# A change to a kernel

A Trainium2 kernel in Tile for eight cores. Each change is traced through the code before it is run; then its result is given, and at the end why.

## The inputs

From the reference program:

~~~python
kernel_name = 'mk_decoder_postln_d1_seqx_r8_688a04'
~~~

The reference program's inputs, by name, type and shape, before any split over the cores:

~~~text
x: bfloat16 [64, 64, 256]
ctx_2048: bfloat16 [64, 64, 256]
L0_attn_qn_g: bfloat16 [256]
L0_attn_qn_b: bfloat16 [256]
L0_attn_kvn_g: bfloat16 [256]
L0_attn_kvn_b: bfloat16 [256]
L0_attn_Wq: bfloat16 [256, 256]
L0_attn_bq: bfloat16 [256]
L0_attn_Wkv: bfloat16 [256, 512]
L0_attn_bkv: bfloat16 [512]
L0_attn_Wo: bfloat16 [256, 256]
L0_attn_bo: bfloat16 [256]
L0_attn_ln_g: bfloat16 [16]
L0_attn_ln_b: bfloat16 [16]
L0_xattn_w_in: bfloat16 [192, 64]
L0_xattn_b_in: bfloat16 [192]
L0_xattn_w_out: bfloat16 [64, 64]
L0_xattn_b_out: bfloat16 [64]
L0_xattn_w_ct: bfloat16 [64, 64]
L0_xattn_b_ct: bfloat16 [64]
L0_ffn_w_gate_up: bfloat16 [2048, 256]
L0_ffn_w_proj: bfloat16 [256, 1024]
~~~

## The kernel

This version passes the check below. Parts that the changes do not touch are left out, as marked.

~~~python
from contextlib import ExitStack
import ml_dtypes
import numpy as np
import concourse.bass as bass
import concourse.tile as tile
from concourse import mybir
ACT = mybir.ActivationFunctionType
ALU = mybir.AluOpType
AX = mybir.AxisListType
BF = mybir.dt.bfloat16
F32 = mybir.dt.float32
N_CORES = 8
def input_shard_spec():
    mesh = ("core_a", "core_b", "hbm")
    return {
        "x": (mesh, None, None),
        "ctx_2048": (mesh, None, None),
        "L0_ffn_w_gate_up": (mesh, None),
        "L0_ffn_w_proj": (None, mesh),
    }
def _consts():
    f = np.arange(128)
# ... lines 23 to 30 left out
    same = (f[:, None] // 16 == f[None, :] // 16).astype(np.float64)
# ... lines 32 to 52 left out
    on = np.ones((128, 64))
# ... lines 54 to 82 left out
    bf = np.concatenate(mats, axis=1).astype(ml_dtypes.bfloat16)
    return f32, bf, cg, cols
def kernel(tc, ins, outs):
    nc = tc.nc
# ... lines 87 to 90 left out
    cg_d = nc.inline_tensor(cg_np, name="cguard")
    with (
        tc.sbuf_pool(name="cst", bufs=1) as cp,
        tc.sbuf_pool(name="wk", bufs=2) as wk,
        tc.sbuf_pool(name="sm", bufs=4) as sm,
        tc.psum_pool(name="ps", bufs=2) as psS,
        tc.psum_pool(name="pg", bufs=1) as psG,
        tc.psum_pool(name="po", bufs=1) as psO,
        tc.psum_pool(name="pm", bufs=2) as psM,
        nc.allow_low_precision(reason="bf16 operands with fp32 accumulation"),
    ):
        def S():
            return psS.tile([128, 1024], F32, name="S", tag="S")
        def G():
            return psG.tile([128, 512], F32, name="G", tag="G")
        def O():
            return psO.tile([128, 512], F32, name="O", tag="O")
        def M(shape, dt=F32):
            return psM.tile(shape, dt, name="M", tag="M")
        onesf = cp.tile([128, 256], BF, name="ones")
        nc.vector.memset(onesf[:], 1.0)
        brow = cp.tile([128, 640], BF, name="brow")
        nc.vector.memset(brow[:].bitcast(F32), 0.0)
        r_bo = cp.tile([128, 256], BF, name="r_bo")
        nc.vector.memset(r_bo[:].bitcast(F32), 0.0)
        ones = onesf
        onec = cp.tile([128, 1], BF, name="onec")
        nc.vector.memset(onec[:], 1.0)
        epsc = cp.tile([128, 1], F32, name="epsc")
        nc.vector.memset(epsc[:], 1e-5)
        nhalf = cp.tile([128, 4], F32, name="nhalf")
        nc.vector.memset(nhalf[:], -0.5)
        dma = nc.sync.dma_start
        one = lambda ap: ap.rearrange("(o n) -> o n", o=1)
        xt = cp.tile([128, 4, 256], BF, name="xt")
        xv = ins["x"].rearrange("(t b) s d -> (b s) t d", b=2)
        dma(out=xt[:, 0:2, :], in_=xv[:, 0:2, :])
        cb = cp.tile([128, cb_np.shape[1]], BF, name="cb")
        c1 = cols["ident"][1]
        c2 = cols["sel"][0]
        dma(out=cb[:, 0:c1], in_=cb_d[:, 0:c1])
        vec = cp.tile([14, 128], BF, name="vec")
        nc.scalar.preload_act_table_set("natural_log_exp_and_others")
        for i, nm in enumerate(["qn_g", "qn_b", "kvn_g", "kvn_b"]):
            eng = nc.scalar if i < 2 else nc.sync
            eng.dma_start(out=vec[2 * i:2 * i + 2, :], in_=ins["L0_attn_" + nm].rearrange("(c p) -> c p", c=2))
        nc.gpsimd.dma_start(out=vec[8:10, :], in_=ins["L0_attn_bq"].rearrange("(c p) -> c p", c=2))
        nc.gpsimd.dma_start(out=vec[10:14, :], in_=ins["L0_attn_bkv"].rearrange("(c p) -> c p", c=4))
        wkv = cp.tile([128, 2, 512], BF, name="wkv")
        dma(out=wkv[:], in_=ins["L0_attn_Wkv"].rearrange("(c p) n -> p c n", c=2))
        wq = cp.tile([128, 2, 256], BF, name="wq")
        dma(out=wq[:], in_=ins["L0_attn_Wq"].rearrange("(c p) n -> p c n", c=2))
        dma(out=cb[:, c1:c2], in_=cb_d[:, c1:c2])
        gb16 = cp.tile([16, 2], BF, name="gb16")
        nc.gpsimd.dma_start(out=gb16[:, 0:1], in_=ins["L0_attn_ln_g"].rearrange("(n o) -> n o", o=1))
        nc.gpsimd.dma_start(out=gb16[:, 1:2], in_=ins["L0_attn_ln_b"].rearrange("(n o) -> n o", o=1))
        cf = cp.tile([128, cf_np.shape[1]], F32, name="cf")
        dma(out=cf[:], in_=cf_d[:, :])
        dma(out=cb[:, c2:], in_=cb_d[:, c2:])
        dma(out=xt[:, 2:4, :], in_=xv[:, 2:4, :])
        bdn = cp.tile([64, 5, 64], BF, name="bdn")
# ... lines 152 to 158 left out
        wo = cp.tile([128, 2, 256], BF, name="wo")
        dma(out=wo[:], in_=ins["L0_attn_Wo"].rearrange("(c p) n -> p c n", c=2))
        wsh = cp.tile([128, 768], BF, name="wsh")
# ... lines 162 to 165 left out
        enc = cp.tile([128, 4, 256], BF, name="enc")
        dma(out=enc[:], in_=ins["ctx_2048"].rearrange("(t b) s d -> (b s) t d", b=2))
        C = lambda nm: cb[:, cols[nm][0]:cols[nm][1]]
# ... lines 169 to 182 left out
        r_bout = cp.tile([128, 128], BF, name="r_bout")
        nc.vector.memset(r_bout[:].bitcast(F32), 0.0)
        bx = cp.tile([128, 5, 2, 64], BF, name="bx")
        binq, bink, binv, bout, bctr = (bx[:, i].rearrange("p u f -> p (u f)") for i in range(5))
        def ln_stats(src_list, tag):
            n = len(src_list)
            st = sm.tile([128, n, 6], F32, name="st" + tag, tag="st" + tag)
            mv = sm.tile([128, n, 2], F32, name="mv" + tag, tag="mv" + tag)
            for i, s in enumerate(src_list):
                nc.vector.bn_stats(out=st[:, i, :], in_=s)
            for i, s in enumerate(src_list):
                nc.vector.bn_aggr(out=mv[:, i, :], in_=st[:, i, :])
            return mv
        def rstd_pool(var, n, eps, tag):
            ve = sm.tile([128, n], F32, name="ve" + tag, tag="ve" + tag)
            nc.gpsimd.tensor_scalar(out=ve[:], in0=var, scalar1=eps, scalar2=1.0, op0=ALU.add, op1=ALU.mult)
            rs = sm.tile([128, n], F32, name="rs" + tag, tag="rs" + tag)
            nc.gpsimd.tensor_tensor(out=rs[:], in0=ve[:], in1=nhalf[:, 0:n], op=ALU.pow)
            return rs
        def rstd_act(var, n, tag):
            ve = sm.tile([128, n], F32, name="ve" + tag, tag="ve" + tag)
            nc.scalar.activation(out=ve[:], in_=var, func=ACT.Ln, bias=epsc[:, 0:1])
            rs = sm.tile([128, n], F32, name="rs" + tag, tag="rs" + tag)
            nc.scalar.activation(out=rs[:], in_=ve[:], func=ACT.Exp, scale=-0.5)
            return rs
        def ln_apply(dst, src, tag, act=False):
            mv = ln_stats([src], tag)
            rs = rstd_act(mv[:, :, 1], 1, tag) if act else rstd_pool(mv[:, :, 1], 1, 1e-5, tag)
            return nc.vector.tensor_scalar(out=dst, in0=src, scalar1=mv[:, 0, 0:1], scalar2=rs[:, 0:1],
                                           op0=ALU.subtract, op1=ALU.mult)
        vself, vx = [], []
        for i in range(2):
            v = cp.tile([128, 2, 16, 32], BF, name=f"vself{i}")
            vself.append(v)
            v = cp.tile([128, 4, 16, 32], BF, name=f"vx{i}")
            vx.append(v)
        for v in (vself[0], vself[1], vx[0], vx[1]):
            nc.gpsimd.memset(v[:].bitcast(F32), 0.0)
        xn = cp.tile([128, 4, 256], BF, name="xn")
        x1 = cp.tile([128, 4, 256], BF, name="x1")
        x2 = cp.tile([128, 4, 256], BF, name="x2")
        vecT = cp.tile([128, 14], F32, name="vecT")
        vecb = cp.tile([128, 14], BF, name="vecb")
        gpar = cp.tile([128, 2, 2], F32, name="gpar")
        bdt = cp.tile([128, 5, 128], BF, name="bdt")
        nc.gpsimd.memset(bdt[:].bitcast(F32), 0.0)
        wqs = cp.tile([128, 2, 256], BF, name="wqs")
        wkvs = cp.tile([128, 2, 512], BF, name="wkvs")
        marks = {}
        wrm = psO.tile([128, 512], F32, name="O", tag="O")
        def warm(rhs, n):
            w = int(rhs.shape[-1])
            for _ in range(n):
                nc.tensor.matmul(wrm[:, 0:w], lhsT=onesf[:, 0:128], rhs=rhs, start=True, stop=True)
        def setup_vec():
            pv = M([128, 14], BF)
            nc.tensor.transpose(pv[:], vec[:], ident[0:14, 0:14])
            nc.vector.tensor_copy(out=vecT[:], in_=pv[:])
            nc.vector.tensor_copy(out=vecb[:], in_=pv[:])
            for c in range(2):
                nc.vector.tensor_scalar(out=wkvs[:, c, :], in0=wkv[:, c, :], scalar1=vecT[:, 4 + c:5 + c], scalar2=None,
                                        op0=ALU.mult)
            for c in range(2):
                nc.vector.tensor_scalar(out=wqs[:, c, :], in0=wq[:, c, :], scalar1=vecT[:, c:c + 1], scalar2=None,
                                        op0=ALU.mult)
        bcol = cp.tile([128, 6], BF, name="bcol")
        def setup_bias():
            pr = M([128, 6])
            nc.tensor.matmul(pr[:], lhsT=ident, rhs=vecb[:, 8:14], start=True, stop=False, skip_group_check=True)
            for j in (2, 3, 4, 5, 0, 1):
                w, v, fs = (wq, 2, 128 * j) if j < 2 else (wkv, 6, 128 * j - 256)
                for c in range(2):
                    nc.tensor.matmul(pr[:, j:j + 1], lhsT=w[:, c, fs:fs + 128], rhs=vecb[:, v + c:v + c + 1], start=False,
                                     stop=(j == 1 and c == 1), skip_group_check=True)
            nc.vector.tensor_copy(out=bcol[:], in_=pr[:])
        def setup_bo():
            pr = M([128, 256])
            for c in range(2):
                nc.tensor.matmul(pr[0:1, :], lhsT=bcol[:, 4 + c:5 + c], rhs=wo[:, c, :], start=(c == 0), stop=False)
            nc.tensor.matmul(pr[0:1, :], lhsT=onec[:], rhs=brow[:, 384:640], start=False, stop=True)
            nc.scalar.copy(out=r_bo[0:1, :], in_=pr[0:1, :])
        def setup_gb():
            pg = M([128, 2])
            nc.tensor.matmul(pg[:], lhsT=rep[0:16, :], rhs=gb16[:], start=True, stop=True)
            gbv = cp.tile([128, 2], F32, name="gbv")
            nc.vector.tensor_copy(out=gbv[:], in_=pg[:])
            g2b = cp.tile([128, 2], F32, name="g2b")
            nc.vector.tensor_scalar(out=g2b[:], in0=gbv[:], scalar1=gbv[:, 0:1], scalar2=None, op0=ALU.mult)
            for p in range(2):
                nc.vector.tensor_scalar(out=gpar[:, p, :], in0=g2b[:], scalar1=parm[:, p:p + 1], scalar2=None, op0=ALU.mult)
        state = {}
        chk = cp.tile([128, 8], F32, name="chk")
        cgt = cp.tile([128, 1152], BF, name="cgt")
        def check(c, z, rz):
            junk = wk.tile([128, 256], BF, name="junk")
            nc.vector.scalar_tensor_tensor(out=junk[:], in0=z, scalar=1.0, in1=rz, op0=ALU.mult, op1=ALU.mult,
                                           accum_out=chk[:, c:c + 1])
        wall = cp.tile([128, 8, 768], BF, name="wall")
        def weights():
            w3 = wsh[:].rearrange("p (g e) -> p g e", e=64)
            gs = cp.tile([128, 12], F32, name="gs")
# ... lines 284 to 286 left out
            gsb = cp.tile([128, 12], BF, name="gsb")
            nc.vector.tensor_scalar(out=gsb[:], in0=gs[:], scalar1=1.0 / 64.0, scalar2=None, op0=ALU.mult)
            nc.vector.tensor_scalar(out=gsb[:], in0=gsb[:], scalar1=1e-8, scalar2=None, op0=ALU.max)
            gt = cp.tile([128, 2, 12], F32, name="gt")
# ... lines 291 to 293 left out
            qa = cp.tile([128, 12, 64], BF, name="qa")
            qb = cp.tile([128, 12, 64], BF, name="qb")
            state["w"] = (w3, gt, gsb, qa, qb)
        def weights_q(e):
            w3, gt, gsb, qa, qb = state["w"]
            if True:
                g_ = slice(4 * e, 4 * e + 4)
                bc4 = lambda ap: ap[:, g_].rearrange("p (g o) -> p g o", o=1).broadcast_to([128, 4, 64])
                nc.vector.tensor_tensor(out=qa[:, g_], in0=w3[:, g_], in1=bc4(gt[:, 0, :]), op=ALU.is_gt)
                nc.vector.tensor_tensor(out=qb[:, g_], in0=w3[:, g_], in1=bc4(gt[:, 1, :]), op=ALU.is_lt)
                nc.gpsimd.tensor_tensor(out=qa[:, g_], in0=qa[:, g_], in1=qb[:, g_], op=ALU.subtract)
                nc.gpsimd.tensor_tensor(out=qa[:, g_], in0=qa[:, g_], in1=bc4(gsb[:]), op=ALU.mult)
            state["qf"] = qa[:].rearrange("p g e -> p (g e)")
        def weights_send():
# ... lines 308 to 315 left out
            wmine = cp.tile([128, 768], BF, name="wmine")
            nc.scalar.copy(out=wmine[:], in_=pw[:])
            with tc.collective(replica_groups=[list(range(8))], shared_outs=[wall[:]], sems=1) as cc:
                (recv,) = cc.sems
                cc.remote_dma_broadcast_einops(wall[:], wmine[:], remote_sem=recv, repeat="R p f -> S p R f")
                cc.wait_inc(recv, 16, acquire=[wall[:]])
        def setup_x():
            pb = M([128, 5, 64])
            for j in range(5):
                for u in range(2):
                    if j < 4:
                        nc.tensor.matmul(pb[64 * u:64 * u + 64, j, :], lhsT=bdn[:, j, :], rhs=ident[0:64, 0:64],
                                         start=True, stop=True)
                    else:
                        nc.tensor.matmul(pb[64 * u:64 * u + 64, j, :], lhsT=ident[0:64, 0:64], rhs=bdn[:, j, :],
                                         start=True, stop=True)
# ... lines 332 to 334 left out
            for u in range(2):
                nc.gpsimd.tensor_copy(out=bx[:, :, u, :], in_=brow[:, 0:320].rearrange("p (j f) -> p j f", j=5))
        def setup_bout():
            pv_ = M([128, 1])
            nc.tensor.matmul(pv_[:], lhsT=binv, rhs=onec[:], start=True, stop=True)
            bvc = cp.tile([128, 1], BF, name="bvc")
            nc.vector.tensor_copy(out=bvc[:], in_=pv_[:])
            pb2 = M([128, 128])
            nc.tensor.matmul(pb2[0:1, :], lhsT=bvc[:], rhs=bdt[:, 3, :], start=True, stop=False)
            nc.tensor.matmul(pb2[0:1, :], lhsT=onec[:], rhs=bout, start=False, stop=True)
            nc.vector.tensor_copy(out=r_bout[0:1, :], in_=pb2[0:1, :])
        def softmax_rows(sc, n, w, mul, neg, scale):
            v = lambda tl: tl[:].rearrange("p (h k) -> p h k", k=w)
            b = lambda st: st[:].rearrange("p (h o) -> p h o", o=1).broadcast_to([128, n, w])
            s_ = wk.tile([128, 1024], F32, name="gs_", bufs=1)
            mx = sm.tile([128, n], F32, name=f"gm{n}")
            pb = wk.tile([128, 1024], BF, name="gp_", bufs=1)
# ... lines 352 to 354 left out
            nc.vector.tensor_reduce(out=mx[:], in_=v(s_), axis=AX.X, op=ALU.max)
            nc.vector.tensor_tensor(out=v(s_), in0=v(s_), in1=b(mx), op=ALU.subtract)
            nc.scalar.activation(out=s_[:], in_=s_[:], func=ACT.Exp, scale=scale)
            nc.vector.tensor_reduce(out=mx[:], in_=v(s_), axis=AX.X, op=ALU.add)
            nc.vector.reciprocal(out=mx[:], in_=mx[:])
            nc.vector.tensor_tensor(out=v(pb), in0=v(s_), in1=b(mx), op=ALU.mult)
            return pb
        def self_scores_safe(P, qk, qm):
            cq = lambda o: cgt[:, o:o + 64].rearrange("p (o k) -> p o k", o=1).broadcast_to([128, 8, 64])
            def part(rp):
# ... lines 365 to 374 left out
                both = wk.tile([128, 512], F32, name="gboth")
                nc.vector.tensor_copy(out=both[:].rearrange("p (r n) -> p r n", r=2),
                                      in_=sc[:].rearrange("p (r n) -> p r n", r=2)[:, :, 0:256])
                return (lambda tl: tl[:, 512 * rp:512 * rp + 512].rearrange("p (h k) -> p h k", k=64),
                        both[:].rearrange("p (h k) -> p h k", k=64))
            pb = softmax_rows([part(0), part(1)], 16, 64, cq(0), cq(576), 0.25)
# ... lines 381 to 387 left out
        def x_score_safe(t, k):
# ... lines 389 to 407 left out
            P = wk.tile([128, 2, 320], BF, name="Px", tag="Px", bufs=10)
            nc.vector.tensor_copy(out=P[:], in_=st[:].rearrange("p (g n) -> p g n", g=2)[:, :, 0:320])
            Ps[k] = P
        def self_gen(t, safe=False):
            def bank():
                if t > 0 or safe:
                    return G()[:]
                return S()[:, 0:512]
            mv = ln_stats([xt[:, t, :]], "0")
            rs = rstd_act(mv[:, :, 1], 1, "0") if t < 2 else rstd_pool(mv[:, :, 1], 1, 1e-5, "0")
            nc.vector.tensor_scalar(out=xn[:, t, :], in0=xt[:, t, :], scalar1=mv[:, 0, 0:1],
                                    scalar2=rs[:, 0:1], op0=ALU.subtract, op1=ALU.mult)
            yield
            pt = M([128, 2, 128], BF)
            for c in range(2):
                nc.tensor.transpose(pt[:, c, :], xn[:, t, c * 128:(c + 1) * 128], ident)
            xT = wk.tile([128, 2, 128], BF, name="xT")
            (nc.scalar.copy if t < 2 else nc.vector.tensor_copy)(out=xT[:], in_=pt[:])
            msq = sm.tile([128, 1], F32, name="msq")
            nc.vector.scalar_tensor_tensor(out=msq[:], in0=mv[:, :, 0], scalar=mv[:, 0, 0:1], in1=mv[:, :, 1], op0=ALU.mult,
                                           op1=ALU.add)
            nc.vector.tensor_scalar(out=msq[:], in0=msq[:], scalar1=1e-24, scalar2=6.4e6, op0=ALU.max, op1=ALU.mult)
            erc = sm.tile([128, 1], BF, name="erc")
# ... lines 431 to 434 left out
            for j in (2, 3, 0, 1):
                w, fs = (wqs, 128 * j) if j < 2 else (wkvs, 128 * j - 256)
                for c in range(2):
                    nc.tensor.matmul(p4[:, j, :], lhsT=w[:, c, fs:fs + 128], rhs=xT[:, c, :], start=(j == 2 and c == 0),
                                     stop=False, skip_group_check=True)
            nc.tensor.matmul(p4, lhsT=ident, rhs=bcol[:, 0:4].rearrange("p (j o) -> p j o", o=1).broadcast_to([128, 4, 128]),
                             start=False, stop=True, skip_group_check=True)
            qb_ = wk.tile([128, 512], BF, name="qb_")
            nc.scalar.copy(out=qb_[:], in_=p)
            rc = wk.tile([128, 512], BF, name="rc")
            rsn = wk.tile([128, 512], BF, name="rsn")
# ... lines 446 to 454 left out
            for u in range(2):
                ps_ = slice(64 * u, 64 * u + 64)
                dst = vs[ps_, u].rearrange("p h c -> p (h c)").rearrange("p (n c) -> p n c", c=64)
                f = dst[:, :, 0:16]
                dst = bass.AP(f.tensor, f.offset, [list(f.ap[0]), [64, 8], [48, 2], [1, 16]])
                nc.scalar.copy(out=dst, in_=pvv[ps_].rearrange("p (n a d) -> p n a d", a=2, d=16))
            yield
            cps = bank()
            nc.tensor.matmul(cps, lhsT=mT, rhs=rc[:], start=True, stop=False)
            nc.tensor.matmul(cps, lhsT=mswT, rhs=rsn[:], start=False, stop=True)
            csb = wk.tile([128, 4, 128], BF, name="csb")
            csq = wk.tile([128, 4, 128], BF, name="csq")
# ... lines 467 to 474 left out
            lnv = sm.tile([128, 128], F32, name="lnv")
            nc.scalar.activation(out=lnv[:], in_=pvar[:], func=ACT.Ln)
            rst = sm.tile([128, 128], BF, name="rst")
            nc.scalar.activation(out=rst[:], in_=lnv[:], func=ACT.Exp, scale=-0.5)
            yield
            qk = wk.tile([128, 4, 128], BF, name="qk")
            qm = wk.tile([128, 2, 2, 128], BF, name="qm")
# ... lines 482 to 490 left out
            P = wk.tile([128, 4, 256], BF, name="P")
            if safe:
                self_scores_safe(P, qk, qm)
            for rp in range(0 if safe else 2):
                sc = S()
                for r in range(2):
# ... lines 497 to 499 left out
                for j in range(2):
                    for r in range(2):
                        rr = slice(64 * rp + 32 * r, 64 * rp + 32 * r + 32)
                        for b in range(2):
                            ts = slice(64 * b, 64 * b + 64)
                            nc.tensor.matmul(sc[64 * b:64 * b + 64, 512 * r + 128 * j:512 * r + 128 * j + 128],
                                             lhsT=qk[rr, 2 + j, ts], rhs=qm[rr, j, :, ts], start=False, stop=True,
                                             skip_group_check=True)
                pp = P[:, 2 * rp:2 * rp + 2, :]
                marks[t, "mask"] = nc.scalar.activation(out=pp, in_=sc[:].rearrange("p (r n) -> p r n", r=2)[:, :, 0:256], func=ACT.Exp, scale=0.25)
            yield
            P6 = P[:].rearrange("p r (j a q) -> p r j a q", j=2, a=2)
# ... lines 512 to 514 left out
            for b in range(2):
                for a in range(2):
                    for r in range(4):
                        nc.tensor.matmul(z4[32 * r:32 * r + 32, :, b, :], lhsT=osel[:, b, a, :],
                                         rhs=P6[:, r, :, a, :], start=(a == 0 and b == 0),
                                         stop=False, skip_group_check=True)
            for j in range(2):
                for b in range(2):
                    for a in range(2):
                        for r in range(4):
                            nc.tensor.matmul(o4[32 * r:32 * r + 32, j, b, :], lhsT=vs[:, b, 8 * j + 2 * r + a, :],
                                             rhs=P6[:, r, j, a, :], start=False, stop=(a == 1 and j == 1 and b == 1),
                                             skip_group_check=True)
            lnz = wk.tile([128, 256], F32, name="lnz")
            nc.scalar.activation(out=lnz[:], in_=zo[:, 256:512], func=ACT.Ln)
            rz = wk.tile([128, 256], F32, name="rz")
            nc.scalar.activation(out=rz[:], in_=lnz[:], func=ACT.Exp, scale=-1.0)
            aT = wk.tile([128, 2, 128], BF, name="aT")
            nc.vector.tensor_tensor(out=aT[:].rearrange("p j n -> p (j n)"), in0=zo[:, 0:256], in1=rz[:], op=ALU.mult)
            if not safe:
                check(t, zo[:, 256:512], rz[:])
            yield
            po = M([128, 256])
            nc.tensor.matmul(po[:], lhsT=ident, rhs=xt[:, t, :], start=True, stop=False)
            nc.tensor.matmul(po[:], lhsT=ones[:, 0:128], rhs=r_bo[:], start=False, stop=False)
            for c in range(2):
                nc.tensor.matmul(po[:], lhsT=aT[:, c, :], rhs=wo[:, c, :], start=False, stop=(c == 1))
            marks[t] = ln_apply(x1[:, t, :], po[:], "1", act=True)
            yield
        def x_prep(t):
            xx = x1[:, t, :]
            pqk = M([128, 2, 256])
            for j, b in enumerate((binq, bink)):
                nc.tensor.matmul(pqk[:, j, :], lhsT=bdt[:, j, :], rhs=xx, start=True, stop=False)
                nc.tensor.matmul(pqk[:, j, :], lhsT=b, rhs=ones[:], start=False, stop=True)
            qks = wk.tile([128, 2, 256], BF, name="qks")
            nc.scalar.copy(out=qks[:], in_=pqk[:])
            qm = wk.tile([128, 4, 256], BF, name="xqm")
            for i in range(4):
                if i < 3 or t == 0:
                    nc.vector.tensor_scalar(out=qm[:, i, :], in0=qks[:, 0, :], scalar1=quadm[:, i:i + 1], scalar2=None,
                                            op0=ALU.mult)
                else:
                    nc.gpsimd.tensor_scalar(out=qm[:, i, :], in0=qks[:, 0, :], scalar1=quadm[:, i:i + 1], scalar2=1.0,
                                            op0=ALU.mult, op1=ALU.mult)
            pvv = M([128, 2, 128])
            for c in range(2):
                nc.tensor.matmul(pvv[:, c, :], lhsT=xx[:, 128 * c:128 * c + 128], rhs=bdt[:, 2, :], start=True, stop=True)
            vs = vx[t % 2]
            fl = vs[:].rearrange("p c h k -> p (c h k)").rearrange("p (g k) -> p g k", k=128)
            src = pvv[:].rearrange("p c (g i d) -> p (c g) i d", i=4, d=8)
            def put(p0, p1, g0, s0, n):
                f = fl[p0:p1, g0:g0 + n]
                dst = bass.AP(f.tensor, f.offset, [list(f.ap[0]), [128, n], [40, 4], [1, 8]])
                nc.scalar.copy(out=dst, in_=src[p0:p1, s0:s0 + n])
            put(0, 128, 0, 0, 8)
            put(0, 64, 8, 4, 4)
            put(64, 128, 12, 0, 4)
            state[t] = (qks, qm, vs, [None] * 8)
        def x_score(t, k):
            qks, qm, vs, Ps = state[t]
            i, n = k // 2, k % 2
            sc = S()
            pe = k in (0, 4)
            if pe:
                for qd in range(2):
                    nc.tensor.matmul(sc[:, 512 * qd:512 * qd + 320], lhsT=ident, rhs=bandb, start=True, stop=False,
                                     skip_group_check=True)
            kw = dict(start=not pe, stop=True, skip_group_check=True)
            for qd in range(2):
                rr = slice(64 * n + 32 * qd, 64 * n + 32 * qd + 32)
                b = 512 * qd
                kb = lambda k_: qks[rr, 1, 64 * k_:64 * k_ + 64]
                nc.tensor.matmul(sc[0:64, b + 128:b + 320], lhsT=kb(2), rhs=qm[rr, i, 64:256], **kw)
                nc.tensor.matmul(sc[64:128, b:b + 192], lhsT=kb(1), rhs=qm[rr, i, 0:192], **kw)
                nc.tensor.matmul(sc[0:64, b:b + 128], lhsT=kb(0), rhs=qm[rr, i, 0:128], **kw)
                nc.tensor.matmul(sc[64:128, b + 192:b + 320], lhsT=kb(3), rhs=qm[rr, i, 128:256], **kw)
            P = wk.tile([128, 2, 320], BF, name="Px", tag="Px", bufs=10)
            state[t, "mask"] = nc.scalar.activation(out=P[:], in_=sc[:].rearrange("p (g n) -> p g n", g=2)[:, :, 0:320],
                                                    func=ACT.Exp, scale=8.0 ** -0.5)
            Ps[k] = P
            if pe:
                return
            pv4 = P[:].rearrange("p g (s q) -> p g s q", q=64)
            eng = nc.gpsimd if t > 0 and k in (1, 3, 5) else nc.vector
            eng.tensor_tensor(out=pv4, in0=pv4,
                                    in1=band.rearrange("p (o s) q -> p o s q", o=1).broadcast_to([128, 2, 5, 64]),
                                    op=ALU.mult)
        AVSEQ = [(0, 0, 128, 0, 0, 128), (1, 192, 320, 0, 128, 256), (2, 128, 192, 1, 64, 128), (3, 128, 192, 2, 128, 192)]
        def x_av(t, i):
            qks, qm, vs, Ps = state[t]
            if i == 0:
                state[t, "o"] = O()
            o = state[t, "o"]
            for den in range(2):
                base = 256 * den
                for s, (va, a, b, vo, qa, qb) in enumerate(AVSEQ):
                    for n in range(2):
                        for qd in range(2):
                            g = 2 * n + qd
                            P = Ps[2 * i + n]
                            lhsT = oxat[:, vo, i, :] if den else vs[:, va, 8 * n + 4 * qd + i, :]
                            nc.tensor.matmul(o[32 * g:32 * g + 32, base + qa:base + qb], lhsT=lhsT, rhs=P[:, qd, a:b],
                                             start=(s == 0 and i == 0 and den == 0), stop=(s == 3 and i == 3),
                                             skip_group_check=True)
        def x_post_a(t, safe=False):
            o = state[t, "o"]
            rz = wk.tile([128, 256], F32, name="rzx")
            lnz = wk.tile([128, 256], F32, name="lnzx")
            nc.scalar.activation(out=lnz[:], in_=o[:, 256:512], func=ACT.Ln)
            state[t, "rz"] = nc.scalar.activation(out=rz[:], in_=lnz[:], func=ACT.Exp, scale=-1.0)
            oT = wk.tile([128, 256], BF, name="oT")
            nc.vector.tensor_tensor(out=oT[:], in0=o[:, 0:256], in1=rz[:], op=ALU.mult)
            state[t, "oT"] = oT
            if not safe:
                check(4 + t, o[:, 256:512], rz[:])
        def x_post_b(t):
            pw_ = M([128, 256])
            nc.tensor.matmul(pw_[:], lhsT=r_bout[:], rhs=ones[:], start=True, stop=False)
            nc.tensor.matmul(pw_[:], lhsT=bdt[:, 3, :], rhs=state[t, "oT"][:], start=False, stop=True)
            y = wk.tile([128, 256], BF, name="y")
            nc.vector.scalar_tensor_tensor(out=y[:], in0=pw_[:], scalar=0.0, in1=enc[:, t, :], op0=ALU.max, op1=ALU.mult)
            state[t, "y"] = y
        def x_post_c(t):
            pc = M([128, 256])
            nc.tensor.matmul(pc[:], lhsT=ident, rhs=x1[:, t, :], start=True, stop=False)
            nc.tensor.matmul(pc[:], lhsT=bctr, rhs=ones[:], start=False, stop=False)
            nc.tensor.matmul(pc[:], lhsT=bdt[:, 4, :], rhs=state[t, "y"][:], start=False, stop=True)
            ln_apply(x2[:, t, :], pc[:], "2", act=(t < 3))
        ov = out.rearrange("b s d -> (b s) d").rearrange("(r t p) d -> t p r d", r=8, t=4)
        EPS = float(np.finfo(np.float32).eps)
        hh, hs, fin, every, x2T = [], [], [], [], {}
        for t in range(4):
            hh.append(cp.tile([128, 8, 128], BF, name=f"hh{t}"))
            hs.append(cp.tile([128, 8, 128], BF, name=f"hs{t}"))
            w = 256 if t < 3 else 258
            fin.append(cp.tile([128, w], BF, name=f"fin{t}"))
            every.append(cp.tile([128, 8, w], BF, name=f"every{t}"))
        def ffn_in(t):
            pt2 = M([128, 2, 128], BF)
            for c in range(2):
                nc.tensor.transpose(pt2[:, c, :], x2[:, t, 128 * c:128 * c + 128], ident)
            x2T[t] = wk.tile([128, 2, 128], BF, name="x2T")
            nc.vector.tensor_copy(out=x2T[t][:], in_=pt2[:])
        def gu_mm(dst, t, base, g):
            for k in range(4):
                ht = 4 * g + k
                for c in range(2):
                    off = c * 256 + (ht % 2) * 128
                    nc.tensor.matmul(dst[:, 128 * k:128 * k + 128], lhsT=wall[:, base + ht // 2, off:off + 128],
                                     rhs=x2T[t][:, c, :], start=(c == 0), stop=(c == 1))
        def halves(t, g):
            return (hh[t][:, 4 * g:4 * g + 4, :].rearrange("p k n -> p (k n)"),
                    hs[t][:, 4 * g:4 * g + 4, :].rearrange("p k n -> p (k n)"))
        def ffn_early(t, g):
            hv, hq = halves(t, g)
            pg_ = G()
            gu_mm(pg_[:], t, 0, g)
            pu_ = M([128, 512])
            gu_mm(pu_[:], t, 4, g)
            ee = wk.tile([128, 512], BF, name="ee")
            nc.scalar.activation(out=ee[:], in_=pg_[:], func=ACT.Exp, scale=-1.0)
            gu = wk.tile([128, 512], BF, name="gu")
            nc.vector.tensor_copy(out=gu[:], in_=pu_[:])
            nc.vector.tensor_tensor(out=gu[:], in0=gu[:], in1=pg_[:], op=ALU.mult)
            nc.vector.tensor_scalar(out=ee[:], in0=ee[:], scalar1=1e18, scalar2=None, op0=ALU.min)
            ln = wk.tile([128, 512], F32, name="lns")
            nc.scalar.activation(out=ln[:], in_=ee[:], func=ACT.Ln, bias=1.0)
            nc.scalar.activation(out=ee[:], in_=ln[:], func=ACT.Exp, scale=-1.0)
            nc.vector.tensor_tensor(out=hv, in0=gu[:], in1=ee[:], op=ALU.mult)
            nc.gpsimd.tensor_tensor(out=hq, in0=hv, in1=hv, op=ALU.mult)
        def ffn_late(t, g):
            hv, hq = halves(t, g)
            pgu = S()
            gu_mm(pgu[:, 0:512], t, 0, g)
            gu_mm(pgu[:, 512:1024], t, 4, g)
            sg = wk.tile([128, 512], BF, name="sg", bufs=4)
            nc.scalar.activation(out=sg[:], in_=pgu[:, 0:512], func=ACT.Silu)
            nc.vector.tensor_tensor(out=hv, in0=sg[:], in1=pgu[:, 512:1024], op=ALU.mult)
            if (t, g) == (3, 1):
                nc.vector.tensor_tensor(out=hq, in0=hv, in1=hv, op=ALU.mult)
            else:
                nc.scalar.activation(out=hq, in_=hv, func=ACT.Square)
        def ffn_out(t):
            ps_ = M([128, 1])
            for ht in range(8):
                nc.tensor.matmul(ps_[:], lhsT=hs[t][:, ht, :], rhs=onec[:], start=(ht == 0), stop=(ht == 7))
            ms = sm.tile([128, 1], F32, name="ms")
            nc.vector.tensor_scalar(out=ms[:], in0=ps_[:], scalar1=1.0 / 1024.0, scalar2=EPS, op0=ALU.mult, op1=ALU.add)
            inv = sm.tile([128, 1], F32, name="inv")
            nc.gpsimd.tensor_tensor(out=inv[:], in0=ms[:], in1=nhalf[:, 0:1], op=ALU.pow)
            pp = G()
            for ht in range(8):
                nc.tensor.matmul(pp[:, 0:256], lhsT=hh[t][:, ht, :], rhs=wall[:, ht, 512:768], start=(ht == 0),
                                 stop=(ht == 7))
            yy = wk.tile([128, 256], F32, name="yy")
            nc.vector.scalar_tensor_tensor(out=yy[:], in0=pp[:, 0:256], scalar=inv[:, 0:1], in1=x2[:, t, :],
                                           op0=ALU.mult, op1=ALU.add)
            ln_apply(fin[t][:, 0:256], yy[:], "3")
        def ffn_send(t, cc, sem):
            cc.remote_dma_broadcast_einops(every[t][:], fin[t][:], remote_sem=sem, repeat="R p f -> S p R f")
            cc.wait_inc(sem, 16, acquire=[every[t][:]])
            for q in range(2):
                ps = slice(64 * q, 64 * q + 64)
                nc.sync.dma_start(out=ov[t][ps], in_=every[t][ps, :, 0:256])
        def step(g):
            try:
                next(g)
                return True
            except StopIteration:
                return False
        sg_ = [self_gen(t) for t in range(4)]
        with tc.manual_schedule(engines={mybir.EngineType.PE}):
            step(sg_[0])
            warm(onesf[:], 18)
            setup_vec()
            step(sg_[0])
            setup_bias()
            warm(onesf[:], 2)
            step(sg_[1])
            step(sg_[0])
            setup_gb()
            step(sg_[1])
            warm(onesf[:], 3)
            step(sg_[0])
            step(sg_[1])
            step(sg_[0])
            setup_x()
            warm(onesf[:], 2)
            step(sg_[0])
            step(sg_[1])
            warm(onesf[:], 4)
            step(sg_[0])
            with tc.issue_after(marks[0, "mask"].ins):
                weights()
            setup_bo()
            step(sg_[1])
            step(sg_[0])
            step(sg_[1])
            step(sg_[2])
            setup_bout()
            warm(onesf[:], 2)
            step(sg_[0])
            step(sg_[2])
            warm(onesf[:], 6)
            x_prep(0)
            def sa(t):
                if t < 4:
                    step(sg_[t])
            opened = ExitStack()
            def warm_m(n):
                wm = M([128, 512])
                for _ in range(n):
                    nc.tensor.matmul(wm[:], lhsT=ident, rhs=cb[:, 0:512], start=True, stop=True)
            def cc_send(t):
                if t == 0:
                    state["cc"] = opened.enter_context(tc.collective(
                        replica_groups=[list(range(8))], shared_outs=[e[:] for e in every], sems=4))
                ffn_send(t, state["cc"], state["cc"].sems[t])
            FFN = {(2, 0): ("in", 0), (2, 2): ("e", 0, 0), (2, 3): ("e", 0, 1), (3, 0): ("in", 1), (3, 1): ("e", 1, 0),
                   (3, 2): ("e", 1, 1), (3, 3): ("out", 0)}
            def ffn_step(t, i):
                what, *a = FFN.get((t, i), ("",))
                if what == "in":
                    ffn_in(*a)
                elif what == "e":
                    ffn_early(*a)
                elif what == "out":
                    ffn_out(*a)
                    cc_send(*a)
            AHEAD = ("2", "", "", "2p")
            BEHIND = ("1", "b12", "c2", "332")
            def run(t, i, todo):
                for what in todo:
                    if what in "123":
                        sa(t + int(what))
                    elif what == "p" and t < 3:
                        x_prep(t + 1)
                    elif what == "b" and t > 0:
                        x_post_b(t - 1)
                    elif what == "c" and t > 0:
                        x_post_c(t - 1)
            for t in range(4):
                for i in range(4):
                    x_score(t, 2 * i)
                    x_score(t, 2 * i + 1)
                    run(t, i, AHEAD[i] if t + i > 0 else "12")
                    if i > 0:
                        x_av(t, i - 1)
                    elif t > 0:
                        x_av(t - 1, 3)
                        with tc.high_priority():
                            x_post_a(t - 1)
                    run(t, i, BEHIND[i])
                    ffn_step(t, i)
                    if t == 0 and i > 0:
                        with tc.issue_after(state[t, "mask"].ins):
                            weights_q(i - 1)
                    if t == 1 and i == 1:
                        weights_send()
            x_av(3, 3)
            ffn_in(2)
            with tc.high_priority():
                x_post_a(3)
            warm_m(2)
            with tc.high_priority():
                x_post_b(3)
            ffn_late(2, 0)
            with tc.high_priority():
                x_post_c(3)
            ffn_late(2, 1)
        with tc.manual_schedule(engines={mybir.EngineType.PE, mybir.EngineType.Pool}):
            ffn_out(1)
            cc_send(1)
            dev = sm.tile([128, 8], F32, name="dev")
            nc.vector.tensor_scalar(out=dev[:], in0=chk[:], scalar1=-256.0, scalar2=None, op0=ALU.add)
            nc.vector.tensor_tensor(out=dev[:], in0=dev[:], in1=dev[:], op=ALU.mult)
            nc.vector.tensor_scalar(out=dev[:], in0=dev[:], scalar1=1.0 / 16.0, scalar2=None, op0=ALU.is_lt)
            okr = sm.tile([128, 1], F32, name="okr")
            nc.vector.tensor_reduce(out=okr[:], in_=dev[:], axis=AX.X, op=ALU.min)
            nc.vector.tensor_copy(out=fin[3][:, 256:258], in_=okr[:].broadcast_to([128, 2]))
            ffn_in(3)
            ffn_late(3, 0)
            ffn_late(3, 1)
            ffn_out(2)
            cc_send(2)
            ffn_out(3)
            cc_send(3)
            opened.close()
            okm = sm.tile([128, 1], BF, name="okm")
            nc.vector.tensor_reduce(out=okm[:], in_=every[3][:, :, 256], axis=AX.X, op=ALU.min)
            pf = M([1, 1])
            nc.tensor.matmul(pf[:], lhsT=okm[:], rhs=onec[:], start=True, stop=True)
            fi = sm.tile([1, 1], mybir.dt.int32, name="fi")
            nc.vector.tensor_scalar(out=fi[:], in0=pf[:], scalar1=127.5, scalar2=None, op0=ALU.is_lt)
            rv = nc.values_load(fi[0:1, 0:1], min_val=0, max_val=1)
            with tc.If(rv > 0):
                nc.sync.dma_start(out=cgt[:], in_=cg_d[:, :])
                for t in range(4):
                    for _ in self_gen(t, safe=True):
                        pass
                    x_prep(t)
                    for k in range(8):
                        x_score_safe(t, k)
                    for i in range(4):
                        x_av(t, i)
                    x_post_a(t, safe=True)
                    x_post_b(t)
                    x_post_c(t)
                    ffn_in(t)
                    ffn_late(t, 0)
                    ffn_late(t, 1)
                    ffn_out(t)
                with tc.collective(replica_groups=[list(range(8))], shared_outs=[e[:] for e in every], sems=4) as cc:
                    for t in range(4):
                        ffn_send(t, cc, cc.sems[t])
~~~

## The check

Each version is built for the chip and then run in the instruction-level simulator with its race detector on. The run must end, and the outputs must be finite and agree with the reference within bounds. A version can fail by a data race, a semaphore race, a deadlock, NaN or inf, wrong values, a read of memory that it has not written, or a refusal by the build. The simulator fills memory that was never written with NaN and refuses most reads of bytes that still belong to an earlier tile. Tile gives a tile its slot at its first write; tiles of one tag take their slots in the order in which the code first writes them, while other ready work may be reordered; a deadlock over slots is found when the kernel is built.

## Change 1, to the kernel above

~~~diff
--- before.py
+++ after.py
@@ -635,11 +635,14 @@
             y = wk.tile([128, 256], BF, name="y")
             nc.vector.scalar_tensor_tensor(out=y[:], in0=pw_[:], scalar=0.0, in1=enc[:, t, :], op0=ALU.max, op1=ALU.mult)
             state[t, "y"] = y
-        def x_post_c(t):
+        def x_post_c(t, split=False):
             pc = M([128, 256])
             nc.tensor.matmul(pc[:], lhsT=ident, rhs=x1[:, t, :], start=True, stop=False)
             nc.tensor.matmul(pc[:], lhsT=bctr, rhs=ones[:], start=False, stop=False)
             nc.tensor.matmul(pc[:], lhsT=bdt[:, 4, :], rhs=state[t, "y"][:], start=False, stop=True)
+            if split:
+                mv = ln_stats([pc[:]], "2")
+                return pc[:], mv, rstd_pool(mv[:, :, 1], 1, 1e-5, "2")
             ln_apply(x2[:, t, :], pc[:], "2", act=(t < 3))
         ov = out.rearrange("b s d -> (b s) d").rearrange("(r t p) d -> t p r d", r=8, t=4)
         EPS = float(np.finfo(np.float32).eps)
@@ -683,34 +686,50 @@
             nc.scalar.activation(out=ee[:], in_=ln[:], func=ACT.Exp, scale=-1.0)
             nc.vector.tensor_tensor(out=hv, in0=gu[:], in1=ee[:], op=ALU.mult)
             nc.gpsimd.tensor_tensor(out=hq, in0=hv, in1=hv, op=ALU.mult)
-        def ffn_late(t, g):
-            hv, hq = halves(t, g)
+        gup, sgs, pps, invs, lns = {}, {}, {}, {}, {}
+        def late_mm(t, g):
             pgu = S()
             gu_mm(pgu[:, 0:512], t, 0, g)
             gu_mm(pgu[:, 512:1024], t, 4, g)
             sg = wk.tile([128, 512], BF, name="sg", bufs=4)
             nc.scalar.activation(out=sg[:], in_=pgu[:, 0:512], func=ACT.Silu)
-            nc.vector.tensor_tensor(out=hv, in0=sg[:], in1=pgu[:, 512:1024], op=ALU.mult)
+            gup[t, g], sgs[t, g] = pgu, sg
+        def late_h(t, g):
+            hv, hq = halves(t, g)
+            nc.vector.tensor_tensor(out=hv, in0=sgs[t, g][:], in1=gup[t, g][:, 512:1024], op=ALU.mult)
             if (t, g) == (3, 1):
                 nc.vector.tensor_tensor(out=hq, in0=hv, in1=hv, op=ALU.mult)
             else:
                 nc.scalar.activation(out=hq, in_=hv, func=ACT.Square)
-        def ffn_out(t):
+        def out_sq(t):
             ps_ = M([128, 1])
             for ht in range(8):
                 nc.tensor.matmul(ps_[:], lhsT=hs[t][:, ht, :], rhs=onec[:], start=(ht == 0), stop=(ht == 7))
             ms = sm.tile([128, 1], F32, name="ms")
             nc.vector.tensor_scalar(out=ms[:], in0=ps_[:], scalar1=1.0 / 1024.0, scalar2=EPS, op0=ALU.mult, op1=ALU.add)
-            inv = sm.tile([128, 1], F32, name="inv")
-            nc.gpsimd.tensor_tensor(out=inv[:], in0=ms[:], in1=nhalf[:, 0:1], op=ALU.pow)
-            pp = G()
+            invs[t] = sm.tile([128, 1], F32, name="inv")
+            nc.gpsimd.tensor_tensor(out=invs[t][:], in0=ms[:], in1=nhalf[:, 0:1], op=ALU.pow)
+        def out_mm(t):
+            pp = O() if t == 2 else G()
             for ht in range(8):
                 nc.tensor.matmul(pp[:, 0:256], lhsT=hh[t][:, ht, :], rhs=wall[:, ht, 512:768], start=(ht == 0),
                                  stop=(ht == 7))
+            pps[t] = pp
+        def out_y(t):
             yy = wk.tile([128, 256], F32, name="yy")
-            nc.vector.scalar_tensor_tensor(out=yy[:], in0=pp[:, 0:256], scalar=inv[:, 0:1], in1=x2[:, t, :],
+            nc.vector.scalar_tensor_tensor(out=yy[:], in0=pps[t][:, 0:256], scalar=invs[t][:, 0:1], in1=x2[:, t, :],
                                            op0=ALU.mult, op1=ALU.add)
-            ln_apply(fin[t][:, 0:256], yy[:], "3")
+            mv = ln_stats([yy[:]], "3")
+            lns[t] = (yy[:], mv, rstd_pool(mv[:, :, 1], 1, 1e-5, "3"))
+        def ln_finish(dst, t):
+            src, mv, rs = lns[t]
+            nc.vector.tensor_scalar(out=dst, in0=src, scalar1=mv[:, 0, 0:1], scalar2=rs[:, 0:1],
+                                    op0=ALU.subtract, op1=ALU.mult)
+        def ffn_out(t):
+            out_sq(t)
+            out_mm(t)
+            out_y(t)
+            ln_finish(fin[t][:, 0:256], t)
         def ffn_send(t, cc, sem):
             cc.remote_dma_broadcast_einops(every[t][:], fin[t][:], remote_sem=sem, repeat="R p f -> S p R f")
             cc.wait_inc(sem, 16, acquire=[every[t][:]])
@@ -782,8 +801,8 @@
                 elif what == "out":
                     ffn_out(*a)
                     cc_send(*a)
-            AHEAD = ("2", "", "", "2p")
-            BEHIND = ("1", "b12", "c2", "332")
+            AHEAD = ("", "", "", "2p")
+            BEHIND = ("21", "b12", "c2", "332")
             def run(t, i, todo):
                 for what in todo:
                     if what in "123":
@@ -798,14 +817,16 @@
                 for i in range(4):
                     x_score(t, 2 * i)
                     x_score(t, 2 * i + 1)
-                    run(t, i, AHEAD[i] if t + i > 0 else "12")
-                    if i > 0:
+                    run(t, i, AHEAD[i] if t + i > 0 else "1")
+                    if i > 1:
                         x_av(t, i - 1)
-                    elif t > 0:
+                    elif i == 0 and t > 0:
                         x_av(t - 1, 3)
                         with tc.high_priority():
                             x_post_a(t - 1)
                     run(t, i, BEHIND[i])
+                    if i == 1:
+                        x_av(t, 0)
                     ffn_step(t, i)
                     if t == 0 and i > 0:
                         with tc.issue_after(state[t, "mask"].ins):
@@ -819,13 +840,19 @@
             warm_m(2)
             with tc.high_priority():
                 x_post_b(3)
-            ffn_late(2, 0)
-            with tc.high_priority():
-                x_post_c(3)
-            ffn_late(2, 1)
-        with tc.manual_schedule(engines={mybir.EngineType.PE, mybir.EngineType.Pool}):
-            ffn_out(1)
-            cc_send(1)
+            late_mm(2, 0)
+        with tc.manual_schedule(engines={mybir.EngineType.PE, mybir.EngineType.Pool, mybir.EngineType.DVE}):
+            lns["x"] = x_post_c(3, split=True)
+            late_mm(2, 1)
+            late_h(2, 0)
+            ln_finish(x2[:, 3, :], "x")
+            out_sq(1)
+            ffn_in(3)
+            late_h(2, 1)
+            late_mm(3, 0)
+            late_mm(3, 1)
+            out_mm(1)
+            out_y(1)
             dev = sm.tile([128, 8], F32, name="dev")
             nc.vector.tensor_scalar(out=dev[:], in0=chk[:], scalar1=-256.0, scalar2=None, op0=ALU.add)
             nc.vector.tensor_tensor(out=dev[:], in0=dev[:], in1=dev[:], op=ALU.mult)
@@ -833,12 +860,19 @@
             okr = sm.tile([128, 1], F32, name="okr")
             nc.vector.tensor_reduce(out=okr[:], in_=dev[:], axis=AX.X, op=ALU.min)
             nc.vector.tensor_copy(out=fin[3][:, 256:258], in_=okr[:].broadcast_to([128, 2]))
-            ffn_in(3)
-            ffn_late(3, 0)
-            ffn_late(3, 1)
-            ffn_out(2)
+            late_h(3, 0)
+            ln_finish(fin[1][:, 0:256], 1)
+            cc_send(1)
+            out_sq(2)
+            out_mm(2)
+            late_h(3, 1)
+            out_y(2)
+            out_sq(3)
+            out_mm(3)
+            ln_finish(fin[2][:, 0:256], 2)
+            out_y(3)
             cc_send(2)
-            ffn_out(3)
+            ln_finish(fin[3][:, 0:256], 3)
             cc_send(3)
             opened.close()
             okm = sm.tile([128, 1], BF, name="okm")
@@ -862,8 +896,9 @@
                     x_post_b(t)
                     x_post_c(t)
                     ffn_in(t)
-                    ffn_late(t, 0)
-                    ffn_late(t, 1)
+                    for g in range(2):
+                        late_mm(t, g)
+                        late_h(t, g)
                     ffn_out(t)
                 with tc.collective(replica_groups=[list(range(8))], shared_outs=[e[:] for e in every], sems=4) as cc:
                     for t in range(4):
~~~

### Trace

1. The diff, hunk by hunk.
 a. `x_post_c(t, split=False)`: with `split`, the `M` tile `pc` and its statistics are returned and `x2` is not written. Tags `st2`, `mv2`, `ve2`, `rs2`.
 b. `ffn_late` becomes `late_mm` (`S`, `sg`) and `late_h` (`hh`, `hs`). `ffn_out` becomes `out_sq` (`M`, `ms`, `inv`), `out_mm` (`O` for t=2, else `G`), `out_y` (`yy`, `st3`, `mv3`, `ve3`, `rs3`) and `ln_finish`.
 c. `AHEAD`, `BEHIND`: the step `2` at i=0 goes behind.
 d. `x_av(t, 0)` moves behind `BEHIND[1]`.
 e. The tail is interleaved, with DVE also in manual order and `x_post_c(3)` and `late_mm(2, 1)` inside that block.
 f. The fallback under `tc.If` uses the new names.

2. Hunk c. For t=0, i=0 the old list was `"12"` then `"1"`: sg1, sg2, sg1. The new one is `"1"`, then `"21"`: the same. For t=1, i=0 the old order was sg3, `x_av(0,3)`, `x_post_a(0)`, sg2; the new one is `x_av(0,3)`, `x_post_a(0)`, sg3, sg2. The number of steps per generator is unchanged, and each generator still advances in the same sequence.

3. Hunk d and the single `O` slot. Does a step with an accumulator in `O` now fall inside an open one? The definition of `zo` is in omitted lines of self_gen, so its bank is not known. `O` is opened by `x_av(t,0)` and last read in `x_post_a(t)`, one outer trip later at i=0 (for t=3, after the loop). The old open interval began before `b12`; the new one begins after it and ends at the same place. The steps of `b12` leave the interval, and `21` at i=0 lies after `x_post_a(t-1)` and before `x_av(t,0)`. For t=0 nothing is open at i=0. Only the shifted sg(t+2) step changes sides at i=0, and it moves from inside the interval to outside it. The interval shrinks, so no new holder can collide with it, whichever bank `zo` has.

4. Does `x_av(t,0)` still precede whatever reuses its inputs? It reads `Ps[0]`, `Ps[1]` and `vx[t%2]`. At i=1 the scores 0 to 3 are written; scores 4 and 5 come at i=2, after the moved call. With `bufs=10`, the most live `Px` tiles in the main loop are four or so. `vx[t%2]` is rewritten by `x_prep(t+2)`, a whole trip later. `x_post_b(t-1)` reads `oT`, not `O`. The loop order at i=2, `if i > 1: x_av(t, i - 1)`, gives x_av(t,1), so the chain 0,1,2,3 keeps `start` on the first call.

5. The `S` slots in the tail (two slots of two banks). `late_mm(2,0)` takes one, `late_mm(2,1)` the other. `late_mm(3,0)` needs the first; its last reader is `late_h(2,0)`, written earlier. `late_mm(3,1)` needs the second; `late_h(2,1)` stands two lines above `late_mm(3,0)`. The `sg` tag has four slots for (2,0), (2,1), (3,0), (3,1), so all can be live at once. In the fallback each `late_mm` is followed by its `late_h`.

6. The `M` slots (two). Sequence: `pw_`(3), `pc`, `ps_`(1), `pt2`(3), `ps_`(2), `ps_`(3). `pc` is now held up to `ln_finish(x2[:, 3, :], "x")`. Can a third `M` be wanted before that? Between the two lines come `late_mm(2,1)` and `late_h(2,0)`, which use `S`. `ps_`(1) comes after and takes the slot of `pw_`, freed by `y`. `pt2` takes that of `pc`, whose last reader is the `ln_finish` before it. No circular wait.

7. `G` and `O`. `out_mm(1)` uses `G`, read by `out_y(1)` at once. `out_mm(2)` takes `O`; its earlier holder is the accumulator of t=3, read by `x_post_a(3)` including `check(7, ...)`, all before. `out_mm(3)` takes `G` after `out_y(1)`. Holding `pp` of t=2 until `out_y(2)` thus blocks nothing. In the fallback `x_post_a(2)` precedes `out_mm(2)`, and `out_y(2)` precedes the next trip.

8. SBUF rotation. `yy` has two slots: t=0 slot 0, t=1 slot 1, t=2 slot 0, t=3 slot 1. `out_y(3)` overwrites t=1, whose `ln_finish(fin[1]...)` is earlier. `inv` has four tiles for t=0..3 and four slots; the `3` statistics tags likewise. `x2T[3]` takes the slot of `x2T[1]`, last read by `ffn_early(1,1)` at (3,2), while `x2T[2]` remains for `late_mm(2,1)`.

9. Manual order across PE, Pool and DVE. Can two queues wait on each other? DVE head: statistics of `pc`, which need PE and the earlier `y`. Pool gives `rs`. DVE `late_h(2,0)` needs the Silu on ACT. `ln_finish` writes x2[3]; PE's transposes of `ffn_in(3)` follow. `ms`(1) needs only the `hs[1]` matmuls, and those stand before the transposes. `out_y(1)` needs `out_mm(1)`, behind `late_mm(3,1)` on PE, which needs `late_h(2,1)`, earlier on DVE. Each waited-on instruction stands earlier in the code, so program order itself is a valid execution.

10. Later part. `cc_send(1)` needs fin[1], written one line above. `out_sq(2)` needs both Squares of t=2 on ACT, following `late_h(2,1)`. `out_sq(3)` needs hs[3]: g=0 by ACT, g=1 by DVE in `late_h(3,1)`, above it. If Pool is held by the receive of sem 1, inv(2) is late, but all eight cores send their fin[1] before that point, so the receive is met. `cc_send(2)` has fin[2] from `ln_finish(..., 2)`, and Pool's `rs` of `out_y(3)` precedes it. `cc_send(3)` follows the final `ln_finish`. Semaphores keep `sems[t]` with one send each, in the order 0,1,2,3.

11. First readers. `fin[3][:, 256:258]` is written from `okr` before `cc_send(3)`, and columns 0:256 by `ln_finish`. x2[3] is read by `ffn_in(3)` and `out_y(3)`, both after `lns["x"]` is finished. `dev` reads `chk`, whose last column comes from `check(7, ...)` in `x_post_a(3)`. `gup`, `sgs`, `pps`, `invs`, `lns` are each filled before use with keys that match, and the fallback refills them.

12. Operands. `late_h`: SBUF `sg` with PSUM `pgu`. `out_y`: PSUM `pp` with SBUF `x2`. `ln_finish` for `"x"`: one PSUM tensor and two SBUF pointer scalars. The Trainium skill's PSUM page allows VectorE one tensor input from PSUM, and each has at most one. Pool's operands `var`, `ve`, `ms`, `nhalf` are all SBUF, so its ban on PSUM is kept. The bn_stats read of `pc` existed inside `ln_apply`.

13. Numerics. `x_post_c(3)` used `act=(t < 3)`, so t=3 already took `rstd_pool` with 1e-5; the formula is the same. `out_y` plus `ln_finish` equals `ln_apply(..., "3")` with act False. t=2 in `O` starts with `start=(ht == 0)`, which clears the old bits of that bank, and no other group is open there.

14. The fallback under DVE manual order includes omitted lines (softmax_rows, x_score_safe, part), which cannot be checked here. The printed lines run in sequence, with writes before reads.

15. Weighing. No certain fault was found. The riskiest new access is the late read of `pc` by `ln_finish(x2[:, 3, :], "x")`, closed by its place ahead of `out_sq(1)` and `ffn_in(3)`, which take the next `M` tiles. The second is `O()` for t=2, closed by `x_post_a(3)`. What remains is unseen scheduler behaviour with DVE in manual order. The forecast is a pass.

Verdict before the run: it passes the check (chance of passing: 86 in 100).

### Result

The version passed the check.

## Why change 1 passed

A near version deadlocked:

~~~text
concourse.bass_interp.DeadlockException: Deadlock detected!
Tile O_2161 (needed by I-2162, InstMatmult from kernel.py::715) is waiting for a slot of tag 'O' (without tag= or offset=, a tile's tag is its name) of pool 'po' (bufs=1); all of that tag's slots are held by O_1931.
If the tiles on a line above must be live at the same time, raise bufs= for their tag or give some of them another tag.
Core 0, ins I-2163, InstMatmult from kernel.py::715 deadlocked waiting for instruction I-2162, InstMatmult from kernel.py::715 to start in instruction I-2163
[cut]
~~~

From that version to this one:

~~~diff
--- before.py
+++ after.py
@@ -711,5 +711,5 @@
             nc.gpsimd.tensor_tensor(out=invs[t][:], in0=ms[:], in1=nhalf[:, 0:1], op=ALU.pow)
         def out_mm(t):
-            pp = G() if t % 2 else O()
+            pp = O() if t == 2 else G()
             for ht in range(8):
                 nc.tensor.matmul(pp[:, 0:256], lhsT=hh[t][:, ht, :], rhs=wall[:, ht, 512:768], start=(ht == 0),
~~~

The easiest place to break is the single `O` slot (`bufs=1`). `ffn_out(0)` runs at (3, 3), from `(3, 3): ("out", 0)`. By then `x_av(3, 0)`, `x_av(3, 1)` and `x_av(3, 2)` have opened and partly filled the t=3 accumulator in `O`. It is released only after `x_post_a(3)`, and that needs `x_av(3, 3)`, which is written after the loop. PE is in manual order, so a matmul at (3, 3) that needs the `O` slot for a new tile blocks the very matmuls that would free it.

The line `pp = O() if t == 2 else G()` gives t=0 the `G` bank. Of the `out_mm` calls in the main path only `out_mm(2)` takes `O`, in the tail, after `x_post_a(3)`. In the fallback `x_post_a(t)` precedes `ffn_out(t)`.

The near version had `pp = G() if t % 2 else O()`, which sends t=0 to `O`. Its message reports `O_2161` waiting for the only slot, held by `O_1931`. The hunk header puts the message's line 715 at the matmul of `out_mm`, and the two versions differ only for t=0, so the waiting tile is `out_mm(0)`'s `pp`. The message does not name the holder's code; by the printed order, the tile that has the slot at (3, 3) is the t=3 accumulator. That the one slot is still held comes from the message; that its last reader is in `x_post_a(3)` comes from the code. The near version on a chip: not run.

The trace in hindsight. The forecast was right. Step 7 rightly placed `out_mm(2)`, which takes `O` after `x_post_a(3)` has read the t=3 accumulator. It did not walk `out_mm(0)` at (3, 3), the trip where the near version stops.

Step 5 is false in "stands two lines above `late_mm(3,0)`": `late_h(2, 1)` is directly above it, and two lines above `late_mm(3, 1)`; the slot order still holds. Step 10's condition "If Pool is held by the receive of sem 1" never arises, since `cc.wait_inc` by default holds no engine.

Steps 3 and 14 touch left-out lines (`zo`'s bank, the safe path); step 3's conclusion holds whichever bank `zo` has. The result settles step 15's doubt about DVE in manual order for the build and for the path that the simulator ran; whether that run entered the `tc.If` arm is not shown.

To carry over. When a tile is moved to another single-slot PSUM tag, check every call with its argument, early calls inside the main loop included, for an accumulator still open in that tag whose closing matmuls come later on the manually ordered PE.
